# A change to a kernel

A Trainium2 kernel in raw Bass. Each change is traced through the code before it is run; then its result is given, and at the end why.

## The inputs

The reference program's inputs, by name, type and shape:

~~~text
L0_attn_x: float32 [16, 1024, 256]
L0_attn_ln_gamma: float32 [256]
L0_attn_ln_beta: float32 [256]
L0_attn_Wq: float32 [256, 256]
L0_attn_bq: float32 [256]
L0_attn_Wk: float32 [256, 256]
L0_attn_bk: float32 [256]
L0_attn_Wv: float32 [256, 256]
L0_attn_bv: float32 [256]
L0_attn_Wo: float32 [256, 256]
L0_attn_bo: float32 [256]
L0_ffn_combine_weights: float32 [2048, 8]
L0_ffn_top_idx: int32 [512, 8]
L0_ffn_W1: float32 [8, 256, 1024]
L0_ffn_b1: float32 [8, 1024]
L0_ffn_W2: float32 [8, 1024, 256]
L0_ffn_b2: float32 [8, 256]
L0_c: float32 [16, 256]
L0_wmod: float32 [256, 1536]
~~~

## The kernel

This version passes the check below. Parts that the changes do not touch are left out, as marked.

~~~python
from contextlib import ExitStack
import concourse.bass as bass
import numpy as np
from concourse import mybir
F32 = mybir.dt.float32
BF16 = mybir.dt.bfloat16
I32 = mybir.dt.int32
U32 = mybir.dt.uint32
ALU = mybir.AluOpType
ACT = mybir.ActivationFunctionType
AX = mybir.AxisListType
P = 128
HEADS = 16
NG = 4
HG = HEADS // NG
DMA = 16
# ... lines 17 to 33 left out
def build(nc, a, out):
    x = a["L0_attn_x"]
    B, L, D = x.shape
    DH = D // HEADS
    T = L // P
# ... lines 39 to 41 left out
    SEL = a["L0_ffn_combine_weights"].shape[0]
    C = a["L0_ffn_top_idx"].shape[0]
    FF = a["L0_ffn_W1"].shape[2]
    SB = SEL // L
    assert (DH, KC, ROWS) == (16, 2, 96) and L == 1024 and B % 2 == 0 and SEL == SB * L
# ... lines 47 to 56 left out
    sum_d = nc.dram_tensor("sum_rows", [SEL + P, D], F32, kind="Internal").ap()
    with ExitStack() as outer:
# ... lines 59 to 66 left out
        stored = [outer.enter_context(nc.semaphore(f"p3_stored{n}")) for n in range(2)]
        with ExitStack() as middle:
# ... lines 69 to 81 left out
            with ExitStack() as back:
                ffn = Chosen(nc, back, a, SB, D)
                phase3(nc, a, ffn, late, stored, ps, ident, wo, ones3, rsx, nmx, mods_d, out_bias_d, b2_d, att_d, rec_d, tok_d, sum_d, out)
                phase4(nc, a, ffn, ps, ident, mask, ones3, tok_d, sum_d, out)
# ... lines 86 to 103 left out
def phase0(nc, a, ps, f, unit0, rsx, nmx, ident, mask, cos_t, sin_t, w_all, wo, bcol, ones3, mods_d, out_bias_d, b2_d, tok_d):
    B, _, D = mods_d.shape
# ... lines 106 to 108 left out
    L = cos_t.shape[1]
    T = L // P
    HALF_DH = DH // 2
    scale = DH ** -0.5
    with ExitStack() as ctx:
# ... lines 114 to 154 left out
        stored = sem("p0_stored")
# ... lines 156 to 175 left out
        def _(sp):
# ... lines 177 to 187 left out
            for dst, src in loads:
                sp.dma_start(dst, src).then_inc(loaded, DMA)
# ... lines 190 to 194 left out
            sp.dma_start(mods_d, rows[:, :, :]).then_inc(stored, DMA)
            sp.wait_ge(rows_done, 2)
            sp.dma_start(out_bias_d, ob3[:, :, :]).then_inc(stored, DMA)
            sp.wait_ge(rows_done, 3)
            sp.dma_start(b2_d.rearrange("k (e d) -> e k d", e=E), b2p[:, :, :]).then_inc(stored, DMA)
            sp.wait_ge(stored, 3 * DMA)
            sp.wait_ge(comb, DMA)
        @block.scalar
        def _(act):
            act.wait_ge(c_in, 2 * DMA)
            nc.scalar.activation(e[:, :], c[:, :], ACT.Exp, scale=-1.0).then_inc(exp_done, 1)
            with nc.allow_non_contiguous_dma("one column per contraction chunk or rotation half"):
                for dst, src in small:
                    act.dma_start(dst, src).then_inc(small_in, DMA)
# ... lines 209 to 351 left out
def phase1(nc, x, ps, f, ident, cos_t, sin_t, w_all, bcol, rsx, nmx, unit0, mask, mods_d, q_d, k_d, v_d):
    B, L, D = x.shape
    T = L // P
# ... lines 355 to 362 left out
    with ExitStack() as ctx:
# ... lines 364 to 430 left out
        def _(sp):
# ... lines 432 to 441 left out
            def store(b):
                p = b % 2
                if b == B - 1:
                    save_half(sp, 0, 0, (0, 1))
                    save_half(sp, 1, 0, (0, 1))
                sp.wait_ge(v_copied, b * T + T)
                for g in range(NG):
                    sp.dma_start(v_d[b, g], v_st[:, p, g].rearrange("p t n -> p (t n)")).then_inc(v_stored[p], DMA)
                if b == B - 1:
                    save_half(sp, 0, 1, (0, 1))
                    save_half(sp, 1, 1, (0,))
                else:
                    for which in range(2):
                        save_rows(sp, b, which)
            for b in range(RING + 2):
                load(b)
            for b in range(B):
# ... lines 459 to 464 left out
                store(b)
# ... lines 466 to 543 left out
        def _(act):
# ... lines 545 to 566 left out
            def copy_v(b, t):
# ... lines 568 to 571 left out
                dst = v_st[:, p, :, t, :].rearrange("p g (h n) -> p g h n", h=HG)[:, :, :, 0:D // HEADS]
                nc.scalar.copy(dst, ps[:, PS_V, t % 2 * D:t % 2 * D + D].rearrange("p (g h n) -> p g h n", g=NG, h=HG)) \
# ... lines 574 to 706 left out
        T = L // P
# ... lines 708 to 716 left out
def load_unit(sp, b, g, q, k, v, q_d, k_d, v_d, qk_in, v_in):
    row = lambda d, part, n: d[b, g, part:part + n].rearrange("s (d h) t -> (s d) h t", h=HG)
    for dst, src in (
# ... lines 720 to 722 left out
    ):
        sp.dma_start(dst, src).then_inc(qk_in, DMA)
# ... lines 725 to 730 left out
        T, KC = L // P, D // P
# ... lines 732 to 785 left out
def phase2(nc, a, B, L, ps, ident, mask, unit0, o, mods_d, out_bias_d, rec_d, q_d, k_d, v_d, max_d, att_d):
    T = L // P
# ... lines 788 to 800 left out
    cut = lambda pieces: sum(len(p[1]) for p in pieces if diag(p))
# ... lines 802 to 830 left out
    with ExitStack() as ctx:
# ... lines 832 to 874 left out
        def _(sp):
# ... lines 876 to 885 left out
            def store(un, c):
                b, g, u = un
                wait_apart(sp, o_copied, u * 2 + c + 1)
                sp.dma_start(att_d[b, g, :, c * HALF:(c + 1) * HALF], o_sb[:, c, :]).then_inc(o_stored[c], DMA)
# ... lines 890 to 893 left out
            def step(un, ahead):
                b, g, u = un
                final = isinstance(b, int) and b == LAST
                if not (isinstance(b, int) and b == 0 and g == 0):
# ... lines 898 to 901 left out
                    store(was, 1)
                if not (final and g == NG - 1):
                    maxima(unit(b, g + 1))
                store(un, 0)
# ... lines 906 to 926 left out
            def epilogue():
                store(unit(LAST, NG - 1), 1)
# ... lines 929 to 962 left out
        def _(dve):
# ... lines 964 to 976 left out
            def largest(un, s):
# ... lines 978 to 982 left out
                if per == 4:
                    src = ps[:, at:at + 2, :].rearrange("p b (r n) -> p b r n", r=4)
                    dst = m[:, :, 0:8:4].rearrange("p h t -> p t h")
                elif per == 2:
                    src = ps[:, at:at + 2, :].rearrange("p b (r n) -> p (b r) n", r=2)
                    dst = m[:, :, i]
                else:
                    src = ps[:, at:at + 2, 0:w]
                    dst = mx0[:, g % 2, h:h + 2, i - 4] if i >= 4 and k0 == 0 else m[:, h:h + 2, i]
                dve.tensor_reduce(dst, src, AX.X, ALU.max).then_inc(a_free, 1)
# ... lines 993 to 1132 left out
class Chosen:
    def __init__(self, nc, stack, a, SB, D):
        sb = lambda n, s, d: stack.enter_context(nc.sbuf_tensor(n, s, d))
        sem = lambda n: stack.enter_context(nc.semaphore(n))
        SEL, E = a["L0_ffn_combine_weights"].shape
        C, FF = a["L0_ffn_top_idx"].shape[0], a["L0_ffn_W1"].shape[2]
        KC, FT = D // P, FF // P
        self.SB, self.E, self.CT, self.NT = SB, E, C // P, SEL // P
        self.x2 = sb("x2_all", [P, self.NT, D], F32)
        self.mods = sb("mods_4", [P, SB, 3, D], F32)
        self.idx = sb("idx", [P, self.CT, E], I32)
        self.spare = sb("spare", [P, 1], F32)
        self.zero = sb("zero_rows", [P, D], F32)
        self.b1r = sb("b1r", [E * FT, P], F32)
        self.b2 = sb("b2", [3, E * D], BF16)
        self.w1 = sb("w1", [P, 2, KC, FF], F32)
        self.w2 = sb("w2", [P, 2, FT, D], F32)
        self.gx = sb("gx", [P, 2, self.CT, D + E], F32)
        self.loaded = sem("ffn_loaded")
        self.w_in = (sem("ffn_w_in0"), sem("ffn_w_in1"))
        self.g_in = (sem("ffn_g_in0"), sem("ffn_g_in1"))
        self.spare_in = sem("ffn_spare_in")
        self.h_stored = sem("ffn_h_stored")
        self.LOADED = DMA * (4 + SB)
def gather(pool, f, tok_d, e):
    for c in range(f.CT):
        pool.indirect_dma_start(
            f.gx[:, e % 2, c, :], None, tok_d,
            bass.IndirectOffsetOnAxis(ap=f.idx[:, c, e:e + 1].bitcast(U32), axis=0)).then_inc(f.g_in[e % 2], DMA)
def load_expert(sp, a, f, e, part):
    if part == 0:
        sp.dma_start(f.w1[:, e % 2], a["L0_ffn_W1"][e].rearrange("(k p) f -> p k f", p=P)).then_inc(f.w_in[e % 2], DMA)
    else:
        sp.dma_start(f.w2[:, e % 2], a["L0_ffn_W2"][e].rearrange("(f p) d -> p f d", p=P)).then_inc(f.w_in[e % 2], DMA)
def phase3(nc, a, ffn, o, stored, ps, ident, wo, ones3, rsx, nmx, mods_d, out_bias_d, b2_d, att_d, rec_d, tok_d, sum_d, out):
    x = a["L0_attn_x"]
    B, L, D = x.shape
    NT = ffn.NT
    SEL = NT * P
    T = L // P
    KC = D // P
    DH = D // HEADS
    HALF = L // 2
    SB = (sum_d.shape[0] - P) // L
    PS_R, PS_C = 0, 2
    XR, CR, RR = o.XR, 4, o.RR
    FIRST_H = NT + 6
    LAST_H = SB + (FIRST_H + 2 * NT + 2) // T + 1
    NQ = 2 * KC
    SPREAD_AT, NORM_AT = (0, 1, 3, 4), (1, 2, 4, 5)
    with ExitStack() as ctx:
        sb = lambda n, s, d: ctx.enter_context(nc.sbuf_tensor(n, s, d))
        sem = lambda n: ctx.enter_context(nc.semaphore(n))
        pair = lambda n: (sem(n + "0"), sem(n + "1"))
        num, rec, rows, xb, a2, gate, ob = o.num, o.rec, o.rows, o.xb, o.a2, o.gate, o.ob
        num_in, small_in, x_in, rec_in = o.num_in, o.small_in, o.x_in, o.rec_in
        st = sb("st4", [P, NT, 6], F32)
        ag = sb("ag4", [P, NT, 2], F32)
        sd = sb("sd4", [P, NT], F32)
        rs = sb("rs4", [P, NT], F32)
        nm = sb("nm4", [P, NT], F32)
        eps = sb("eps4", [P, 1], F32)
        st_done, ag_done, sd_done, nm_done = sem("p3_st"), sem("p3_ag"), sem("p3_sd"), sem("p3_nm")
        eps_set, zero_set = sem("p3_eps"), sem("p3_zero")
        xn_done, h_mul, h_done = sem("p3_xn"), sem("p3_h_mul"), sem("p3_h")
        n_t = sb("n_t", [P, 2, KC, L], F32)
        res = sb("res_b", [P, 2, T, D], F32)
        wg = sb("wg", [P, 2, KC, D], F32)
        x2 = sb("x2", [P, 2, T, D], F32)
        spread, norm_done, wg_done = sem("p3_spread"), sem("p3_norm"), sem("p3_wg")
        r_norm, r_mul, r_done = sem("p3_r_norm"), sem("p3_r_mul"), sem("p3_r")
        c_done, x2_done = sem("p3_c"), sem("p3_x2")
        block = ctx.enter_context(nc.Block())
        @block.sync
        def _(sp):
            def load_rec(b):
                reuse(sp, spread, (b - RR + 1) * NQ)
                load_inverse(sp, o, rec_d, b)
            def load_num(b):
                reuse(sp, norm_done, (b - 1) * NQ)
                load_numerators(sp, o, att_d, b)
            def load_x(b):
                reuse(sp, r_done, (b - XR) * T + T)
                load_residual(sp, o, x, mods_d, b)
            def load_small(b):
# ... lines 1218 to 1228 stand in the diff
                      .then_inc(ffn.loaded, DMA)
                with nc.allow_non_contiguous_dma("a few indices per row"):
                    sp.dma_start(ffn.idx[:, :, :], a["L0_ffn_top_idx"].rearrange("(c p) e -> p c e", p=P)) \
                      .then_inc(ffn.loaded, DMA)
                    sp.dma_start(ffn.spare[:, :], a["const_iota"][0:P].rearrange("(p o) -> p o", o=1)) \
                      .then_inc(ffn.loaded, DMA)
                sp.dma_start(ffn.b1r[:, :], a["L0_ffn_b1"].rearrange("e (f p) -> (e f) p", p=P)).then_inc(ffn.loaded, DMA)
                sp.dma_start(ffn.b2[:, :], b2_d).then_inc(ffn.loaded, DMA)
                sp.wait_ge(zero_set, 1)
                sp.dma_start(sum_d[SEL:SEL + P], ffn.zero[:, :]).then_inc(ffn.spare_in, DMA)
            load_sums(sp, o, att_d, B - 1)
            for b in range(B):
                if b + 2 < B:
                    load_small(b + 2)
                    load_num(b + 2)
                if b + XR - 1 < B and b >= 1:
                    load_x(b + XR - 1)
                if b == 1:
                    save_inverse(sp, o, rec_d, B - 1)
                if b + 3 < B:
                    load_rec(b + 3)
                if b == 1:
                    load_chosen()
                if 5 <= b < 9:
                    load_expert(sp, a, ffn, (b - 5) // 2, (b - 5) % 2)
# ... lines 1254 to 1260 stand in the diff
                sp.wait_ge(ffn.g_in[p], DMA * ffn.CT)
            sp.wait_ge(ffn.loaded, ffn.LOADED)
            sp.wait_ge(ffn.spare_in, DMA)
        @block.vector
        def _(dve):
            def scale_weights(b):
                p = b % 2
                dve.wait_ge(small_in[p], (b // 2 + 1) * 2 * DMA)
                reuse(dve, c_done, (b - 1) * T)
                for k in range(KC):
                    ins = dve.tensor_tensor(wg[:, p, k, :], wo[:, k, :], gate[:, p, :], ALU.mult)
                ins.then_inc(wg_done, 1)
            def normalise(b, q):
                k, half = q % KC, q // KC
                at = slice(half * HALF, (half + 1) * HALF)
                if q == 0:
                    dve.wait_ge(num_in[b % 2], (b // 2 + 1) * KC * DMA)
                    reuse(dve, c_done, (b - 1) * T)
                dve.wait_ge(spread, b * NQ + q + 1)
                dve.tensor_tensor(n_t[:, b % 2, k, at], num[:, b % 2, k, at], ps[:, PS_R + q % 2, :], ALU.mult) \
                   .then_inc(norm_done, 1)
            def finish(b, t):
                n = b * T + t
                if t == 0:
                    reuse(dve, stored[b % 2], b // 2 * DMA)
                dve.wait_ge(c_done, n + 1)
                dve.wait_ge(r_done, n + 1)
                dst = ffn.x2[:, n, :] if b < SB else x2[:, b % 2, t, :]
                dve.tensor_tensor(dst, ps[:, PS_C + n % CR, 0:D], res[:, b % 2, t, :], ALU.add).then_inc(x2_done, 1)
            def prepare(e):
                if e == 0:
                    dve.memset(eps[:, :], EPS).then_inc(eps_set, 1)
                if 0 <= e < NT:
                    dve.wait_ge(x2_done, e + 1)
                    dve.bn_stats(st[:, e, :], ffn.x2[:, e, :]).then_inc(st_done, 1)
                if 1 <= e <= NT:
                    dve.wait_ge(st_done, e)
                    dve.bn_aggr(ag[:, e - 1, :], st[:, e - 1, :]).then_inc(ag_done, 1)
                if e == NT + 4:
                    dve.wait_ge(sd_done, 1)
                    dve.reciprocal(rs[:, :], sd[:, :]).then_inc(nm_done, 1)
                    dve.wait_ge(nm_done, 1)
                    dve.wait_ge(ag_done, NT)
                    dve.scalar_tensor_tensor(nm[:, :], ag[:, :, 0], -1.0, rs[:, :], ALU.mult, ALU.mult).then_inc(nm_done, 1)
                n, late = divmod(e - FIRST_H, 2)
                if late == 1 and 0 <= n - 1 < NT:
                    dve.wait_ge(h_mul, n)
                    dve.tensor_tensor(ffn.x2[:, n - 1, :], ffn.x2[:, n - 1, :], ffn.mods[:, (n - 1) // T, 0, :], ALU.add) \
                       .then_inc(h_done, 1)
            scale_weights(0)
            for q in range(NQ):
                normalise(0, q)
            for b in range(B):
                if b + 1 < B:
                    scale_weights(b + 1)
                for t in range(T):
                    if t == 1 and b == 0:
                        invert_sums(dve, o, B - 1)
                    finish(b, t)
                    prepare((b - SB) * T + t)
                    if t in NORM_AT and b + 1 < B:
                        normalise(b + 1, NORM_AT.index(t))
        @block.scalar
        def _(act):
            def first_norm(b, t):
                p = b % 2
                if t == 0:
                    act.wait_ge(x_in[b % XR], (b // XR + 1) * 2 * DMA)
# ... lines 1329 to 1334 stand in the diff
                    act.wait_ge(ag_done, NT)
                    nc.scalar.activation(sd[:, :], ag[:, :, 1], ACT.Sqrt, bias=eps[:, :]).then_inc(sd_done, 1)
                n, late = divmod(e - FIRST_H, 2)
                if late == 0 and 0 <= n < NT:
                    if n == 0:
                        act.wait_ge(nm_done, 2)
                    if n % T == 0:
                        act.wait_ge(stored[n // T], DMA)
                    nc.scalar.activation(ffn.x2[:, n, :], ffn.x2[:, n, :], ACT.Identity, bias=nm[:, n:n + 1],
                                         scale=rs[:, n:n + 1]).then_inc(xn_done, 1)
# ... lines 1345 to 1351 stand in the diff
                p = b % 2
                pool.wait_ge(r_norm, b * T + t + 1)
                if t == 0:
                    pool.wait_ge(x_in[b % XR], (b // XR + 1) * 2 * DMA)
                pool.tensor_tensor(res[:, p, t, :], res[:, p, t, :], a2[:, b % XR, :], ALU.mult).then_inc(r_mul, 1)
                pool.wait_ge(r_mul, b * T + t + 1)
                pool.tensor_tensor(res[:, p, t, :], res[:, p, t, :], xb[:, b % XR, t, :], ALU.add).then_inc(r_done, 1)
            def scale(e):
                n, late = divmod(e - FIRST_H, 2)
                if late == 1 and 0 <= n < NT:
                    if n == 0:
                        pool.wait_ge(ffn.loaded, ffn.LOADED)
                    pool.wait_ge(xn_done, n + 1)
                    pool.tensor_tensor(ffn.x2[:, n, :], ffn.x2[:, n, :], ffn.mods[:, n // T, 1, :], ALU.mult) \
                        .then_inc(h_mul, 1)
            pool.memset(ffn.zero[:, :], 0.0).then_inc(zero_set, 1)
            for b in range(B):
                for t in range(T):
                    residual(b, t)
                    scale((b - SB) * T + t)
                if b in (LAST_H + 2, LAST_H + 3):
                    if b == LAST_H + 2:
                        pool.wait_ge(ffn.h_stored, DMA)
                    gather(pool, ffn, tok_d, b - LAST_H - 2)
        @block.tensor
        def _(pe):
            def spread_rec(b, q):
                k, half = q % KC, q // KC
                n = b * NQ + q
                if q == 0:
                    pe.wait_ge(rec_in[b % RR], (b // RR + 1) * DMA)
                reuse(pe, norm_done, n - 1)
                mine = rows[:, k * (HEADS // KC):(k + 1) * (HEADS // KC), :].rearrange("p h n -> p (h n)")
                pe.matmul(ps[:, PS_R + q % 2, :], mine, rec[:, b % RR, half * HALF:(half + 1) * HALF],
                          start=True, stop=True).then_inc(spread, 1)
            def product(b, t):
                n = b * T + t
                if t == 0:
                    pe.wait_ge(wg_done, b + 1)
                    pe.wait_ge(norm_done, b * NQ + NQ)
                reuse(pe, x2_done, n - CR + 1)
                c = ps[:, PS_C + n % CR, 0:D]
                pe.matmul(c, ones3[:, :], ob[:, b % 4, :], start=True, stop=False)
                for k in range(KC):
                    ins = pe.matmul(c, n_t[:, b % 2, k, t * P:(t + 1) * P], wg[:, b % 2, k, :], start=False,
                                    stop=(k == KC - 1))
                ins.then_inc(c_done, 1)
            pe.wait_ge(o.rows_done, 1)
            for q in range(NQ):
                spread_rec(0, q)
            for b in range(B):
                for t in range(T):
                    product(b, t)
                    if t in SPREAD_AT and b + 1 < B:
                        spread_rec(b + 1, SPREAD_AT.index(t))
def phase4(nc, a, ffn, ps, ident, mask, ones3, tok_d, sum_d, out):
    SEL, W = tok_d.shape
    D = sum_d.shape[1]
    SB = ffn.SB
    E = W - D
    C = a["L0_ffn_top_idx"].shape[0]
    FF = a["L0_ffn_W1"].shape[2]
    KC, CT, FT, NT = D // P, C // P, FF // P, SEL // P
    PER_B = NT // SB
    PS_X, PS_H, PS_Y, PS_S, PS_I = 0, 2, 4, 6, 7
    YR = 8
    assert SB == 2
    mods, idx, spare, b1r, b2, w1, w2, gx = ffn.mods, ffn.idx, ffn.spare, ffn.b1r, ffn.b2, ffn.w1, ffn.w2, ffn.gx
    loaded, w_in, g_in = ffn.loaded, ffn.w_in, ffn.g_in
    with ExitStack() as ctx:
        sb = lambda n, s, d: ctx.enter_context(nc.sbuf_tensor(n, s, d))
        sem = lambda n: ctx.enter_context(nc.semaphore(n))
        pair = lambda n: (sem(n + "0"), sem(n + "1"))
        idxf = sb("idxf", [P, E * CT], F32)
        b1 = sb("b1", [P, E * FT], F32)
        gx_t = sb("gx_t", [P, KC, C], F32)
        hid = sb("hid", [P, FT, C], F32)
        second = sb("second", [P, E * CT], F32)
        first = sb("first", [P, E * CT], F32)
        later = sb("later", [P, P], F32)
# ... lines 1432 to 1453 left out
        def _(sp):
            for e in range(2, E):
                sp.wait_ge(y_done, (e - 1) * CT)
                for part in range(2):
                    load_expert(sp, a, ffn, e, part)
            sp.wait_ge(added, DMA * E * CT)
            sp.dma_start(out[0:SB].rearrange("b (n p) d -> (b n) (p d)", p=NT),
                         sum_d[0:SEL].rearrange("(n p) d -> n (p d)", p=NT)).then_inc(moved, DMA)
            sp.wait_ge(moved, DMA)
        @block.gpsimd
        def _(pool):
            def add(e, c):
# ... lines 1466 to 1471 left out
                pool.indirect_dma_start(
                    sum_d, bass.IndirectOffsetOnAxis(ap=dest[:, n:n + 1].bitcast(U32), axis=0),
                    ys[:, n % YR, :], None, compute_op=ALU.add).then_inc(added, DMA)
            for e in range(E):
                for c in range(CT):
                    if c == CT - 1 and e + 2 < E:
                        pool.wait_ge(y_scaled, (e + 1) * CT)
                        gather(pool, ffn, tok_d, e + 2)
                    add(e, c)
        @block.vector
        def _(dve):
            dve.wait_ge(loaded, ffn.LOADED)
# ... lines 1484 to 1489 left out
            dve.tensor_scalar(second[:, :], idxf[:, :], float(SEL // SB), None, ALU.is_ge).then_inc(chain, 1)
            dve.tensor_scalar(first[:, :], idxf[:, :], float(SEL // SB), None, ALU.is_lt).then_inc(chain, 1)
# ... lines 1492 to 1563 left out
        def _(pe):
            pe.wait_ge(loaded, ffn.LOADED)
# ... lines 1566 to 1639 left out
def kernel(**inputs):
# ... lines 1641 to 1648 left out
    B, L, D = arrays['L0_attn_x'].shape
# ... lines 1650 to 1656 left out
~~~

## The check

Each version is built for the chip and then run in the instruction-level simulator with its race detector on. The run must end, and the outputs must be finite and agree with the reference within bounds. A version can fail by a data race, a semaphore race, a deadlock, NaN or inf, wrong values, a read of memory that it has not written, or a refusal by the build. The simulator fills memory that was never written with NaN and refuses most reads of bytes that still belong to an earlier tile.

## Change 1, to the kernel above

~~~diff
--- before.py
+++ after.py
@@ -1218,11 +1218,6 @@
                 reuse(sp, wg_done, b - 1)
                 reuse(sp, c_done, (b - 3) * T)
                 load_gate(sp, o, mods_d, out_bias_d, b)
-            def store(b):
-                sp.wait_ge(x2_done, b * T + T)
-                dst = sum_d[b * L:(b + 1) * L] if b < SB else out[b]
-                rows2 = ffn.x2[:, b * T:(b + 1) * T, :] if b < SB else x2[:, b % 2]
-                sp.dma_start(dst.rearrange("(t p) d -> p t d", p=P), rows2).then_inc(stored[b % 2], DMA)
             def load_chosen():
                 for b in range(SB):
                     sp.dma_start(ffn.mods[:, b], mods_d[b, M_SB:M_GB + 1, :].partition_broadcast(P)) \
@@ -1254,7 +1249,6 @@
                 if b == LAST_H:
                     sp.wait_ge(h_done, NT)
                     sp.dma_start(tok_d[:, 0:D].rearrange("(n p) d -> p n d", p=P), ffn.x2[:, :, :]).then_inc(ffn.h_stored, DMA)
-                store(b)
             for p in range(2):
                 sp.wait_ge(stored[p], DMA * (B // 2))
                 sp.wait_ge(ffn.w_in[p], 2 * DMA)
@@ -1329,6 +1323,11 @@
                 reuse(act, x2_done, (b - 2) * T + t + 1)
                 nc.scalar.activation(res[:, p, t, :], xb[:, b % XR, t, :], ACT.Identity, bias=nmx[:, b, t:t + 1],
                                      scale=rsx[:, b, t:t + 1]).then_inc(r_norm, 1)
+            def store(b):
+                act.wait_ge(x2_done, b * T + T)
+                dst = sum_d[b * L:(b + 1) * L] if b < SB else out[b]
+                rows2 = ffn.x2[:, b * T:(b + 1) * T, :] if b < SB else x2[:, b % 2]
+                act.dma_start(dst.rearrange("(t p) d -> p t d", p=P), rows2).then_inc(stored[b % 2], DMA)
             def choose(e):
                 if e == NT + 2:
                     act.wait_ge(eps_set, 1)
@@ -1345,7 +1344,11 @@
             for b in range(B):
                 for t in range(T):
                     first_norm(b, t)
-                    choose((b - SB) * T + t)
+                    choose((b - 1 - SB) * T + t)
+                if b >= 2:
+                    store(b - 2)
+            store(B - 2)
+            store(B - 1)
         @block.gpsimd
         def _(pool):
             def residual(b, t):
~~~

### Trace

1. The hunks in order.
   - SP loses the `store(b)` definition: wait `x2_done`, read `ffn.x2` or `x2`, write `sum_d` or `out`, increment `stored[b % 2]`.
   - SP loses the call at the end of each iteration.
   - ACT gains the same `store`, issued with `act.dma_start`.
   - ACT's `choose` moves one batch later. `store(b - 2)` follows each batch b >= 2, then `store(B - 2)` and `store(B - 1)` come last.

2. Constants: T = 8, SB = 2, NT = 16, NQ = 4, FIRST_H = 22, LAST_H = 2 + 56//8 + 1 = 10. Let position s = 8b + t. On ACT, e is now s - 24; on DVE and Pool it stays s - 16.

3. Count and completion. The loop issues stores 0..B-3, and the tail adds B-2 and B-1. Each parity gets B//2 DMAs. SP still waits `stored[p], DMA * (B // 2)`, so none is unfinished at the block's end. A DMA from ACT is HWDGE, and the Trainium skill's DMA page allows a plain copy there. The operands are the same SBUF and DRAM views, with no cast.

4. Can DVE's slot wait block the store it needs? `finish(2,0)` waits `stored[0]` >= 16, from `store(0)` after ACT's batch 2. ACT's `first_norm(2,7)` needs `x2_done` >= 8, and `store(0)` needs 8; DVE gave 16 before blocking. In general `finish(b,0)` waits for ACT past 8b+7, which needs only `x2_done` >= 8b-8. The count at the block is 8b. The tail stores need 8B-8 and 8B, which need nothing further from ACT. Closed.

5. Is `sd_done` still reachable? `prepare(20)` runs at DVE (4,4), s = 36. ACT's `choose(18)` moved from (4,2) to (5,2), s = 42, so DVE now waits for an ACT step in a later batch. ACT needs `x2_done` >= 27 at `first_norm(5,2)`, 24 for `store(2)`, and `ag_done` 16 from DVE (4,0). DVE has reached 37. The wait closes unless `x_in` for batch 5 is missing; step 7 takes that up.

6. Pool's `scale` for n is at s = 39+2n, waiting for `xn_done` n+1. ACT gives it at s = 46+2n. First trip: Pool (4,7) with `r_done` 40 waits for ACT (5,6), which needs `x2_done` 31 and `nm_done` 2 from DVE (4,4). Middle, n = 8: Pool 55, ACT 62 = (7,6), needs 47 and `stored[1]` from `store(1)`, issued after batch 3. Last, n = 15: Pool 69, ACT 76 = (9,4), needs 61 while Pool has 70. DVE's add is at 41+2n, two positions after Pool's. ACT needs `x2_done` only to 31+2n, which DVE gives before that add. No cycle.

7. Can SP fail to feed ACT's batch b? XR's value is left out, so take the tight case XR = 2. `load_x(b)` is in SP iteration b-1 and waits `r_done` >= 8(b-1), reached by residual 8b-9. Pool scales before it wait for ACT at most 8b-3, still before batch b. `load_num(b+1)` needs `norm_done` 4b, from DVE (b-2,5) at 8b-11, whose h waits reach ACT only about 8b-6. `load_small(b+1)` waits `wg_done` b and `c_done` 8(b-2), both earlier. A larger XR loads sooner. Closed.

8. SP iteration 10 waits `h_done` 16, from DVE s = 71, itself needing ACT 76. Batch 9's inputs are issued in iterations before 10, so SP does not withhold them. Pool's gather after batch 12 then waits `h_stored`, which SP issues without Pool.

9. Can `stored` be met by the wrong increment? `store(2)` requires `x2_done` 24, which follows DVE's `finish(2,0)` wait for 16 on `stored[0]`. So `store(0)` completed before `store(2)` was issued; later pairs repeat this. The DMA page warns about two in-flight DMAs on one semaphore; here there is never more than one per parity.

10. Does the in-place ACT write race a store? Slots 0..7 wait `stored[0]` >= 16 at n = 0, slots 8..15 wait `stored[1]` at n = 8. Both stores precede in ACT's program. `bn_stats` reads finish before `ag_done` 16. Pool and DVE still chain through `xn_done` and `h_mul`. `x2` slots are reused only after `stored` in `finish`.

11. SP loses its `x2_done` throttle. The loads keep their own waits: `wg_done` b-1 for `gate`, `c_done` 8(b-3) for four `ob` slots, `norm_done` for `num`, `spread` for `rec`, `r_done` for `xb` and `a2`. `save_inverse` at b == 1 used to follow `x2_done` >= 8, which came after `invert_sums`; its body is left out, so whether it waits itself is not shown. The printed lines show no fault there.

12. Weighing: no wait cycle, count error or unordered access follows from the printed code. The riskiest new dependence is DVE (4,4) on ACT (5,2), closed by the `x2_done` 27 requirement against 37 available. The riskiest access is the in-place normalise of `ffn.x2`, closed by `act.wait_ge(stored[n // T], DMA)`. The remaining doubt is the hidden wait in `save_inverse`. The forecast is a pass.

Verdict before the run: it passes the check (chance of passing: 86 in 100).

### Result

The version passed the check.

## Why change 1 passed

A near version deadlocked:

~~~text
DeadlockException: Deadlock detected!
simulate(): machine quiescent with 55 timeline(s) still parked — deadlock:
  core 0 I-34151: parked on SemWait { wait: SyncWait { sync_type: semaphore, id: 225, ant_name: Some("p3_norm"), wait_mode: sem_ge_imm, wait_value: Some(24), wait_reg: None }, receive_overhead_ns: 0 }
  core 0 I-34520: parked on SemWait { wait: SyncWait { sync_type: semaphore, id: 100, ant_name: Some("p3_stored0"), wait_mode: sem_ge_imm, wait_value: Some(32), wait_reg: None }, receive_overhead_ns: 11 }
[cut]
~~~

From that version to this one:

~~~diff
--- before.py
+++ after.py
@@ -1345,5 +1345,5 @@
                 for t in range(T):
                     first_norm(b, t)
-                    choose((b - SB) * T + t)
+                    choose((b - 1 - SB) * T + t)
                 if b >= 2:
                     store(b - 2)
~~~

The tight place is DVE's `finish(4,0)`. Its `reuse(dve, stored[b % 2], b // 2 * DMA)` asks `stored0` for 32, so `store(2)` must complete. ACT issues that store only after all of batch 4.

In the near version `choose((b - SB) * T + t)` reaches e = 18 at ACT (4,2). There `act.wait_ge(ag_done, NT)` needs 16, and the sixteenth increment comes from `prepare(16)` at DVE (4,0), after the blocked `finish(4,0)`. That closes a cycle.

`choose((b - 1 - SB) * T + t)` moves e = 18 to ACT (5,2), after `store(2)`. DVE then passes (4,0) and gives `ag_done` 16. At (4,4) it waits for `sd_done`, which ACT can supply, since `first_norm(5,2)` needs `x2_done` 27 and DVE has given 37. `choose(22)` at (5,6) needs `nm_done` 2 from that same (4,4), before DVE's next slot wait at (5,0).

The message shows the near cycle's DVE side: `p3_stored0` parked at 32. The `p3_norm` wait for 24 is likely SP's `load_num(7)`: `norm_done` stands at 20 while DVE is stuck. ACT's parked `ag_done` wait is not in the printed part. The rule comes from the code: a wait must not need an increment that lies behind a wait on its own later work.

On a chip. No chip run of this version is shown, and a pass in the simulator leaves that open.

The trace in hindsight. Step 5 decided it, by placing `choose(18)` at ACT (5,2) with "`ag_done` 16 from DVE (4,0)" and 27 against 37. It did not add that DVE (4,0) first waits for `stored0` 32 from the store after ACT batch 4, the edge that deadlocked the near version.

Step 4 is false in "which needs only `x2_done` >= 8b-8": for b = 5 the ACT batch also waits for `ag_done` 16 at (5,2) and `nm_done` 2 at (5,6). Both are given by DVE batch 4, so its conclusion stands.

Step 12 ranks (4,4) first and omits the (4,0) slot wait. Steps 7 and 11 met left-out lines, XR and `save_inverse`; the pass settles both for the simulator only.

To carry over. When a store moves to the end of a later batch on a queue that also runs other waiting work, list every wait on that queue before the store and check that none needs an increment issued behind the consumer's wait for that store.
